# Earlier expert plan on TensorE and VectorE, its PSUM columns moved to bank 6, a re-cut tail of the tile loop, and attention added in two batches

A Trainium2 kernel in raw Bass, reviewed for correctness before it was run.

## The reference

~~~python
import numpy as np
import jax
import jax.numpy as jnp
def _softmax(x, axis=-1):
    return jax.nn.softmax(x, axis=axis)
def _gelu(x):
    return jax.nn.gelu(x, approximate=True)
def _silu(x):
    return jax.nn.silu(x)
def _sigmoid(x):
    return jax.nn.sigmoid(x)
def _layernorm(x, axis=-1, eps=1e-05):
    m = jnp.mean(x, axis=axis, keepdims=True)
    v = jnp.var(x, axis=axis, keepdims=True)
    return (x - m) / jnp.sqrt(v + eps)
def _scatter_add(tgt, idx, src, axis=0):
    return tgt.at[idx].add(src)
def _segment_sum(src, seg, n):
    return jax.ops.segment_sum(src, seg, n)
kernel_name = 'mk_prb_d1_jaxref_r8_678f8f'
def setup_inputs(seed: int=0):
    np.random.seed(seed)
    _w = jnp.asarray
    def _L0_attn_setup():
        import jax, jax.numpy as jnp
        import numpy as np
        B, T, H = (4, 512, 256)
        G_EPS = 0.5
        LN_EPS = 1e-05
        INIT_STD = 0.02
        def _g_log(x):
            return jnp.where(x >= 0, jnp.log(jax.nn.relu(x) + G_EPS), -jax.nn.softplus(-x))
        key = jax.random.key(seed)
        ks = jax.random.split(key, 4)
        return {'hidden_states': jax.random.normal(ks[0], (B, T, H), jnp.float32), 'W_z': jax.random.normal(ks[1], (H, H), jnp.float32) * INIT_STD, 'b_z': jnp.zeros((H,), jnp.float32), 'W_h': jax.random.normal(ks[2], (H, H), jnp.float32) * INIT_STD, 'b_h': jnp.zeros((H,), jnp.float32), 'ln_w': jnp.ones((H,), jnp.float32), 'ln_b': jnp.zeros((H,), jnp.float32), 'h0': jax.random.normal(ks[3], (H,), jnp.float32) * INIT_STD}
    _L0_attn_in = _L0_attn_setup()
    def _L0_ffn_setup():
        import jax, jax.numpy as jnp
        import numpy as np
        NUM_EXPERTS = 8
        TOP_K = 2
        HIDDEN = 256
        FFN = 704
        BATCH, SEQ = (2, 128)
        key = jax.random.key(seed)
        ks = jax.random.split(key, 5)
        scale = 0.02
        hidden_states = jax.random.normal(ks[0], (BATCH, SEQ, HIDDEN), dtype=jnp.float32)
        w_gate = jax.random.normal(ks[1], (NUM_EXPERTS, HIDDEN), dtype=jnp.float32) * scale
        w1 = jax.random.normal(ks[2], (NUM_EXPERTS, FFN, HIDDEN), dtype=jnp.float32) * scale
        w2 = jax.random.normal(ks[3], (NUM_EXPERTS, HIDDEN, FFN), dtype=jnp.float32) * scale
        w3 = jax.random.normal(ks[4], (NUM_EXPERTS, FFN, HIDDEN), dtype=jnp.float32) * scale
        return {'hidden_states': hidden_states, 'w_gate': w_gate, 'w1': w1, 'w2': w2, 'w3': w3}
    _L0_ffn_in = _L0_ffn_setup()
    _d = {'L0_attn_hidden_states': _L0_attn_in['hidden_states'], 'L0_attn_W_z': _L0_attn_in['W_z'], 'L0_attn_b_z': _L0_attn_in['b_z'], 'L0_attn_W_h': _L0_attn_in['W_h'], 'L0_attn_b_h': _L0_attn_in['b_h'], 'L0_attn_ln_w': _L0_attn_in['ln_w'], 'L0_attn_ln_b': _L0_attn_in['ln_b'], 'L0_attn_h0': _L0_attn_in['h0'], 'L0_ffn_w_gate': _L0_ffn_in['w_gate'], 'L0_ffn_w1': _L0_ffn_in['w1'], 'L0_ffn_w2': _L0_ffn_in['w2'], 'L0_ffn_w3': _L0_ffn_in['w3']}
    _x0 = _d['L0_attn_hidden_states']
    _d['L0_attn_hidden_states'] = jax.random.normal(jax.random.fold_in(jax.random.key(seed), 1), (2, 1024, 256), dtype=_x0.dtype)
    del _x0
    return _d
def reference(L0_attn_hidden_states, L0_attn_W_z, L0_attn_b_z, L0_attn_W_h, L0_attn_b_h, L0_attn_ln_w, L0_attn_ln_b, L0_attn_h0, L0_ffn_w_gate, L0_ffn_w1, L0_ffn_w2, L0_ffn_w3):
    def _L0_attn_ref(hidden_states, W_z, b_z, W_h, b_h, ln_w, ln_b, h0):
        import jax, jax.numpy as jnp
        import numpy as np
        B, T, H = (4, 512, 256)
        G_EPS = 0.5
        LN_EPS = 1e-05
        INIT_STD = 0.02
        def _g_log(x):
            return jnp.where(x >= 0, jnp.log(jax.nn.relu(x) + G_EPS), -jax.nn.softplus(-x))
        Bc, Tc, Hc = hidden_states.shape
        k = hidden_states @ W_z.T + b_z
        log_z = -jax.nn.softplus(-k)
        log_coeffs = -jax.nn.softplus(k)
        log_tilde_h = _g_log(hidden_states @ W_h.T + b_h)
        log_h0 = jnp.broadcast_to(_g_log(h0), (Bc, 1, Hc))
        log_values = jnp.concatenate([log_h0, log_z + log_tilde_h], axis=1)
        a_star = jnp.pad(jnp.cumsum(log_coeffs, axis=-1), ((0, 0), (1, 0), (0, 0)))
        log_h = a_star + jax.lax.cumlogsumexp(log_values - a_star, axis=1)
        log_h = (log_h - log_h.mean()) / jnp.std(log_h, ddof=1)
        h = jnp.exp(log_h)[:, 1:, :]
        x = h + hidden_states
        mu = x.mean(axis=-1, keepdims=True)
        var = x.var(axis=-1, keepdims=True)
        return (x - mu) * jax.lax.rsqrt(var + LN_EPS) * ln_w + ln_b
    def _L0_ffn_ref(hidden_states, w_gate, w1, w2, w3):
        import jax, jax.numpy as jnp
        import numpy as np
        NUM_EXPERTS = 8
        TOP_K = 2
        HIDDEN = 256
        FFN = 704
        BATCH, SEQ = (2, 128)
        B, S, D = hidden_states.shape
        x = hidden_states.reshape(-1, D)
        router_logits = x @ w_gate.T
        routing_weights = jax.nn.softmax(router_logits.astype(jnp.float32), axis=-1)
        routing_weights, selected_experts = jax.lax.top_k(routing_weights, TOP_K)
        routing_weights = routing_weights / jnp.sum(routing_weights, axis=-1, keepdims=True)
        routing_weights = routing_weights.astype(x.dtype)
        out = jnp.zeros_like(x)
        for e in range(NUM_EXPERTS):
            expert_weight = jnp.sum(routing_weights * (selected_experts == e), axis=-1, keepdims=True)
            h = jax.nn.silu(x @ w1[e].T) * (x @ w3[e].T)
            out = out + h @ w2[e].T * expert_weight
        return out.reshape(B, S, D)
    x = L0_attn_hidden_states
    xn = _layernorm(x, axis=-1)
    x = x + _L0_attn_ref(xn, L0_attn_W_z, L0_attn_b_z, L0_attn_W_h, L0_attn_b_h, L0_attn_ln_w, L0_attn_ln_b, L0_attn_h0) + _L0_ffn_ref(xn, L0_ffn_w_gate, L0_ffn_w1, L0_ffn_w2, L0_ffn_w3)
    return x
_drawn_inputs = setup_inputs
def setup_inputs(seed=0):
    import zlib
    import numpy as np
    out = dict(_drawn_inputs(seed))
    spreads = {'L0_attn_b_z': (0.0, 1.18),
     'L0_attn_b_h': (0.0, 0.939),
     'L0_attn_ln_w': (1.0, 0.2),
     'L0_attn_ln_b': (0.0, 0.389)}
    factors = {'L0_attn_h0': 64.0,
     'L0_ffn_w_gate': 6.286,
     'L0_ffn_w1': 5.52,
     'L0_ffn_w2': 5.451,
     'L0_ffn_w3': 5.452,
     'L0_attn_W_h': 6.592}
    for name, (base, spread) in spreads.items():
        noise = np.random.default_rng([zlib.crc32(name.encode()), seed]).standard_normal(out[name].shape)
        drawn = base * np.exp(spread * noise) if base else spread * noise
        out[name] = jnp.asarray(drawn.astype(out[name].dtype))
    for name, factor in factors.items():
        out[name] = (out[name] * factor).astype(out[name].dtype)
    return out
~~~

## The kernel before

This version passed the check below.

Parts that the change does not touch are left out, as marked.

~~~python
import concourse.bass as bass
from concourse import mybir
from contextlib import ExitStack
P = 128
B, T, D = 2, 1024, 256
NTOK = B * T
NT = NTOK // P
Q = D // P
E, F = 8, 704
NTILES = (2 * NTOK + E * (P - 1)) // P
ORDER = (0, 2, 1, 3)
AT = (0, 0, 1, 2)
DEEP = 4
NCOL = -(-NTILES // DEEP) * DEEP + DEEP
LOOP = 4
SURE = 2 * NTOK // P + 1
FULL = F // P
HC = FULL + 1
TAIL = F - FULL * P
W13 = Q * 2 * F
WMAIN = W13 + FULL * D
WALL = WMAIN + D
LOADS = 5 * 16
PARTS_OF_H = 4
PIECES = 4
WP = WALL // PIECES
SMALL = [("wg", Q * E), ("bias", 2 * Q), ("h0", Q), ("wzh", Q * 2 * D), ("ln", 2 * D)]
FIRST = Q * E + 3 * Q
CH = 512
NCH = NTOK // CH
LN_EPS = 1e-5
NSTAT = B * (T + 1) * D
XD = D + 2
PARTS = [(0, 256), (256, 512), (512, F)]
SPLIT = 512
WARM = 96
FILL = 8
LAST_FILL = 12
BIG = 3.0e38
def build_program(nc, x, small, w_main, w_tail, out, xn_dram):
    fp32, f32r, i32 = mybir.dt.float32, mybir.dt.float32r, mybir.dt.int32
    u32, bf16 = mybir.dt.uint32, mybir.dt.bfloat16
    ALU, ACT, AX = mybir.AluOpType, mybir.ActivationFunctionType, mybir.AxisListType
    ds = bass.ds
    ctx = ExitStack()
    with ctx:
        def sb(name, shape, dt=fp32):
            return ctx.enter_context(nc.sbuf_tensor(name, shape, dt))
        def sem(name):
            return ctx.enter_context(nc.semaphore(name))
        xrow = sb("xrow", [P, NT, XD])
        xn = xrow[:, :, 0:D]
        xnT_M = sb("xnT_M", [P, 2 * NTOK])
        xnT = xnT_M[:, :].rearrange("p (q n) -> p q n", q=Q)
        M = xnT_M[:, :].rearrange("p (g t) -> p g t", g=4)
        U = sb("U", [P, 2 * NTOK])
        Ug = U[:, :].rearrange("p (g t) -> p g t", g=4)
        A = sb("A", [P, 2 * NTOK])
# ... lines 59 to 64 left out
        def grid(v):
            return v.rearrange("p (q n) -> p q n", q=Q)
        def chunk_of(v, c):
            return grid(v[:, :])[:, :, c * CH:(c + 1) * CH]
        nns = [grid(tmp[:, 2 + c, :]) for c in range(NCH)]
        l2s = [grid(tmp[:, c, :]) for c in range(2)] + nns[2:]
        g_h = tflat[:, 0:F]
# ... lines 72 to 76 left out
        xT = sb("xT", [P, 2, 2, D], f32r)
        onehot_tile = hT[:, :, :].rearrange("p a n -> p (a n)")[:, 0:2 * NT * NCOL]
        onehot_pos = xT[:, :, :, :].rearrange("p a b n -> p a (b n)")
        work = sb("work", [P, DEEP * (XD + D)])
# ... lines 81 to 124 left out
        def ut(cols):
            at[0] += cols
            return work[:, at[0] - cols:at[0]]
        logit = ut(NT * E)
        t_a, t_b, hot1, hot2, slots = (ut(NT * E) for _ in range(5))
# ... lines 130 to 136 left out
        thr = ut(E * NT)
        dtab, dpad, dtok = (ut(NCOL) for _ in range(3))
        pad_row = ut(NCOL)
        hflat = hst[:, :]
        ht_at = [0]
        def pt(cols):
            ht_at[0] += cols
            return hflat[:, ht_at[0] - cols:ht_at[0]]
        cmp8 = pt(NCOL * E)
        ntile, tend, tstart, last = (pt(E) for _ in range(4))
        when = pt(3 * (E - 1))
        plan_f, eid_f = pt(NCOL + 1), pt(NCOL)
        PS = ctx.enter_context(nc.psum_tensor("PS", [P, 8 * 512], fp32))
        up_wide = PS[:, 0:2 * 512].rearrange("p (n m c) -> p n m c", n=2, m=2)
        w1_ps = [up_wide[:, :, 0, :], PS[:, 2 * 512:2 * 512 + F - SPLIT]]
        w3_ps = [up_wide[:, :, 1, :], PS[:, 2 * 512 + F - SPLIT:2 * 512 + 2 * (F - SPLIT)]]
        sls = [sl[:, 0:SPLIT].rearrange("p (n c) -> p n c", n=2), sl[:, SPLIT:F]]
        g_hs = [g_h[:, 0:SPLIT].rearrange("p (n c) -> p n c", n=2), g_h[:, SPLIT:F]]
        hT_ps = PS[:, 3 * 512:3 * 512 + HC * P]
        xT_ps = PS[:, 5 * 512:5 * 512 + D].rearrange("p (q n) -> p q n", q=Q)
        y_ps = PS[:, 6 * 512:6 * 512 + D]
        stat_ps = PS[:, 7 * 512:7 * 512 + 4]
        tr_ps = PS[:, 7 * 512:8 * 512]
        cumh_ps = PS[:, 7 * 512:8 * 512]
        xT0_ps, xT1_ps = (PS[:, b * 512:b * 512 + D].rearrange("p (q n) -> p q n", q=Q) for b in (7, 6))
        k_ps = PS[:, 0:2 * CH]
        yh_ps = PS[:, 2 * CH:4 * CH]
        cum_ps = PS[:, 4 * CH:6 * CH]
        rank_ps = PS[:, 6 * 512:6 * 512 + NT * E]
        tot_ps = PS[:, 6 * 512 + 128:6 * 512 + 128 + NT * E]
        table_ps = PS[:, 6 * 512 + 256:6 * 512 + 256 + NCOL]
        plan_ps = PS[0:1, 7 * 512 + D:7 * 512 + D + 2 * NCOL]
        logit_ps = PS[:, 7 * 512:7 * 512 + NT * E]
        warm_ps = PS[:, 7 * 512 + 256:7 * 512 + 256 + P]
        s_x = [sem(f"x_loaded{g}") for g in range(8)]
        s_small = sem("small_inputs_loaded")
        s_large = sem("projections_loaded")
        s_raw = sem("expert_loaded")
        s_const = sem("constants_made")
        s_pool = sem("pool_steps")
        s_dve = sem("dve_steps")
        s_act = sem("act_steps")
        s_xn = sem("xn_tiles_by_pool_ready")
        s_xo = sem("xn_tiles_by_act_ready")
        s_xnd = sem("xn_stored")
        s_xtr = sem("xn_transposed")
        s_xnT = sem("xnT_ready")
# ... lines 184 to 195 left out
        s_ab = sem("attention_added")
        s_col = sem("plan_columns_ready")
        s_row = sem("plan_rows_ready")
        s_eid = sem("tile_experts_ready")
        s_ctl = sem("tile_plan_ready")
        s_zin = sem("gap_ready")
# ... lines 202 to 261 left out
        block = ctx.enter_context(nc.Block())
        def hold(eng, s, value):
            eng.wait_ge(s, value)
            eng.nop(nofuse=True)
        def tail(eng, tile, end=None, drain=None):
            used = eng.value_load(tiles[0:1, 0:1], min_val=SURE, max_val=NTILES)
            def nest(j):
# ... lines 269 to 307 left out
        def _(pool):
            n = [0]
            def step(ins):
                n[0] += 1
                ins.then_inc(s_pool, 1)
                pool.wait_ge(s_pool, n[0])
            pool.memset(ident[:, :], 0.0).then_inc(s_const, 1)
            pool.memset(ones[:, :], 1.0).then_inc(s_const, 1)
            pool.memset(tri[:, :], 1.0).then_inc(s_const, 1)
# ... lines 317 to 326 left out
            pool.iota(iota_c[:, :], [[1, P]], base=0, channel_multiplier=0,
                      allow_small_or_imprecise_dtypes=True).then_inc(s_const, 1)
            pool.iota(id_f.rearrange("p (k t) -> p k t", k=2), [[NTOK, 2], [P, NT]], base=1, channel_multiplier=1,
                      allow_small_or_imprecise_dtypes=True).then_inc(s_const, 1)
            pool.iota(pad_row, [[0, NCOL]], base=NTOK + 1, channel_multiplier=1,
                      allow_small_or_imprecise_dtypes=True).then_inc(s_const, 1)
            pool.memset(eps[:, :], LN_EPS).then_inc(s_const, 1)
            pool.wait_ge(s_const, 13)
# ... lines 335 to 341 left out
            def gather(j):
                if j >= DEEP:
                    pool.wait_ge(s_xt, j - DEEP + 1)
                    pool.wait_ge(s_ws, j - DEEP + 1)
                k = j % DEEP
                pool.indirect_dma_start(xg[:, k, :], None, xn_dram,
# ... lines 348 to 355 left out
            def scatter(j, parts):
                rows_added(j, parts)
                pool.wait_ge(s_y, j + 2)
                pool.indirect_dma_start(out, bass.IndirectOffsetOnAxis(sidx[:, j:j + 1], 0),
                                        ysb[:, j % DEEP, :], None, compute_op=ALU.add).then_inc(s_st, 16)
            def add_attention(j, before, parts):
                pool.wait_ge(s_p2, 4 * parts)
                rows_added(j, before)
                for m in range(before, parts):
                    pool.dma_start(out[4 * m * P:4 * (m + 1) * P, :].rearrange("(t p) d -> p t d", p=P),
                                   xn[:, 4 * m:4 * m + 4, :], accum_op=ALU.add).then_inc(s_ab, 16)
            def split_due(before, j):
                done = pool.value_load(plan[0:1, ds(j + 1, 1)], min_val=0, max_val=PIECES * (E - 1))
                with pool.If(before < done):
                    with pool.Fori(before, done) as p:
                        part = pool.snap(p % PIECES * WP)
                        hold(pool, s_hi, p + (PIECES + 1))
                        lo, hi = (wslot(p // PIECES + 1, n, part) for n in (1, 0))
                        pool.tensor_tensor(lo, raw[:, ds(part, WP)], hi.bitcast(fp32), ALU.subtract).then_inc(s_w, 1)
                return done
            for j in range(DEEP + 1):
                gather(j)
            pool.wait_ge(s_idx, 1)
            pool.wait_ge(s_ctl, 1)
            split_due(0, 0)
            def tile(i, u, done=None, parts=PARTS_OF_H, split_first=False):
                j = LOOP * i + (1 + u)
                if j + DEEP < NTILES:
                    gather(j + DEEP)
                if done is None:
                    done = pool.value_load(plan[0:1, ds(j, 1)], min_val=0, max_val=PIECES * (E - 1))
                if split_first:
                    done = split_due(done, j)
                scatter(j - 1, parts)
                return done if split_first else split_due(done, j)
            added = 0
            for i in range(8):
                done = pool.value_load(plan[0:1, ds(LOOP * i + 1, 1)], min_val=0, max_val=PIECES * (E - 1))
                for u in range(LOOP):
                    j = LOOP * i + 1 + u
                    before = added
                    if j in (28, 30, 32):
                        added = j // 2 - 12
                        add_attention(j - 1, before, added)
                    done = tile(i, u, done, added, added > before)
            def drain(j):
                if j + DEEP < NTILES:
                    pool.wait_ge(s_gt[j % DEEP], 16 * ((j + DEEP) // DEEP + 1))
            def end(used):
                for k in range(DEEP):
                    pool.wait_ge(s_gt[k], 16 * len(range(k, SURE + DEEP, DEEP)))
                pool.tensor_copy(scol[:, 0:1], sidx[:, ds(used - 1, 1)]).then_inc(s_sc, 1)
                pool.wait_ge(s_sc, 1)
                pool.wait_ge(s_ab, 16 * PARTS_OF_H)
                whole = pool.value_load(tiles_whole[0:1, 0:1], min_val=SURE - 1, max_val=NTILES - 1)
                hold(pool, s_st, whole * 16)
                hold(pool, s_y, used + 1)
                pool.indirect_dma_start(out, bass.IndirectOffsetOnAxis(scol[:, 0:1], 0),
                                        hst[:, 0:D], None, compute_op=ALU.add).then_inc(s_st, 16)
                hold(pool, s_st, 16 * used)
            tail(pool, tile, end, drain)
        @block.scalar
        def _(act):
            for g in range(1, 8, 2):
                if g == 5:
                    act.dma_start(small_sb[:, 0:FIRST], small[:, 0:FIRST]).then_inc(s_small, 16)
                act.dma_start(xn[:, 2 * g:2 * g + 2, :],
                              x[256 * g:256 * (g + 1), :].rearrange("(t p) d -> p t d", p=P)).then_inc(s_x[g], 16)
            act.dma_start(small_sb[:, FIRST:], small[:, FIRST:]).then_inc(s_large, 16)
            act.wait_ge(s_const, 13)
# ... lines 426 to 440 left out
            def evacuate(m):
                act.wait_ge(s_xtr, m + 1)
                act.activation(xnT[:, :, 2 * P * m:2 * P * (m + 1)].rearrange("p q (t n) -> p t q n", t=2),
                               PS[:, (4 + m % 2) * 512:(5 + m % 2) * 512].rearrange("p (t q n) -> p t q n", t=2, q=Q),
                               ACT.Copy).then_inc(s_xnT, 1)
            def k_part(c):
                act.wait_ge(s_kp, c + 1)
                for q in range(Q):
                    act.activation(chunk_of(U, c)[:, q, :], k_ps[:, q * CH:(q + 1) * CH], ACT.Identity,
                                   bias=bias_sb[:, 0, q:q + 1]).then_inc(s_kb, 1)
            def k_log(c):
                l1 = chunk_of(A, c)
                act.wait_ge(s_kb, 2 * c + 2)
                chain(act.activation(l1, chunk_of(U, c), ACT.Abs))
                chain(act.activation(l1, l1, ACT.Exp, scale=-1.0))
                act.activation(l1, l1, ACT.Ln, bias=1.0).then_inc(s_l1, 1)
            def h_part(c):
                act.wait_ge(s_k, c + 1)
                for sign, dst, b in ((1.0, chunk_of(xnT_M, c), bias_sb[:, 1, :]), (-1.0, nns[c], nbias[:, :])):
                    for q in range(Q):
                        act.activation(dst[:, q, :], yh_ps[:, q * CH:(q + 1) * CH], ACT.Relu,
                                       scale=sign, bias=b[:, q:q + 1]).then_inc(s_yr, 1)
            def h_log(c):
                act.wait_ge(s_yr, 4 * c + 4)
                act.activation(chunk_of(xnT_M, c), chunk_of(xnT_M, c), ACT.Ln, scale=2.0, bias=1.0).then_inc(s_l3, 1)
            def h_exp(c):
                act.wait_ge(s_yr, 4 * c + 4)
                if c >= 2:
                    act.wait_ge(s_uc[c], 1)
# ... lines 470 to 500 left out
            def x_hi(j, slot, src=xT_ps):
                act.wait_ge(s_xt, j + 1)
                act.activation(xT[:, slot, 0, :].rearrange("p (q n) -> p q n", q=Q), src, ACT.Copy).then_inc(s_xhi, 1)
            def row_weight(j):
                k = j % DEEP
                act.wait_ge(s_gt[k], 16 * (j // DEEP + 1))
                act.activation(wrow[:, j:j + 1], xg[:, k, D:D + 1], ACT.Identity, scale=first_pick[:, j:j + 1],
                               bias=xg[:, k, D + 1:D + 2]).then_inc(s_ws, 1)
# ... lines 509 to 524 left out
            def h_hi(j):
                act.wait_ge(s_ht, j + 1)
                act.wait_ge(s_dn, j + 0)
                act.activation(hT[:, 0, :], hT_ps, ACT.Copy).then_inc(s_hhi, 1)
            def silu(j):
                for n in range(2):
                    act.wait_ge(s_up, 2 * j + (n + 1))
                    act.activation(sls[n], w1_ps[n], ACT.Silu).then_inc(s_silu, 1)
            def split_due(before, j):
                done = act.value_load(plan[0:1, ds(j + 1, 1)], min_val=0, max_val=PIECES * (E - 1))
                with act.If(before < done):
# ... lines 536 to 543 left out
            act.wait_ge(s_ht, 1)
            act.activation(hT[:, 0, :], hT_ps, ACT.Copy).then_inc(s_hhi, 1)
            act.wait_ge(s_ctl, 1)
            split_due(0, 0)
            def y_copy(j):
                act.wait_ge(s_dn, j + 1)
                act.wait_ge(s_ws, j + 1)
                if j >= DEEP:
                    act.wait_ge(s_st, 16 * (j - DEEP + 1))
                act.activation(ysb[:, j % DEEP, :], y_ps, ACT.Copy, scale=wrow[:, j:j + 1]).then_inc(s_y, 1)
            def decay(r):
                act.wait_ge(s_D, r + 1)
# ... lines 556 to 605 left out
            def roots(j):
                if j == 18:
                    deviation()
                else:
                    row_deviations((j - 23) // 4)
            def tile(i, u, done=None, table=None, first=None, second=None):
                j = LOOP * i + (1 + u)
                silu(j)
# ... lines 614 to 629 left out
            for i in range(8):
                done = act.value_load(plan[0:1, ds(LOOP * i + 1, 1)], min_val=0, max_val=PIECES * (E - 1))
                for u in range(LOOP):
# ... lines 633 to 637 left out
                    else:
                        done = tile(i, u, done)
            def last_copy(used):
                hold(act, s_ws, used)
                act.activation(wrow[:, NCOL:NCOL + 1], wrow[:, ds(used - 1, 1)], ACT.Copy).then_inc(s_wl, 1)
                act.wait_ge(s_wl, 1)
                hold(act, s_dn, used)
                act.activation(hst[:, 0:D], y_ps, ACT.Copy, scale=wrow[:, NCOL:NCOL + 1]).then_inc(s_y, 1)
            tail(act, tile, last_copy)
        @block.vector
        def _(dve):
# ... lines 649 to 738 left out
            step(dve.tensor_copy(tile_f, slot_i[:, 2, :]))
            oh = onehot_tile.rearrange("p (s c) -> p s c", c=NCOL)
            step(dve.tensor_tensor(oh, iota_c[:, 0:NCOL].rearrange("p (a c) -> p a c", a=1).to_broadcast([P, 2 * NT, NCOL]),
                                   tile_f.rearrange("p (s a) -> p s a", a=1).to_broadcast([P, 2 * NT, NCOL]), ALU.is_equal))
            step(dve.tensor_tensor(oh, oh.bitcast(fp32), id_f.rearrange("p (s a) -> p s a", a=1)
                                   .to_broadcast([P, 2 * NT, NCOL]), ALU.mult))
            n_at = len(AT) - 1
            def plan_columns():
                here = id_f[:, 0:1]
                step(dve.tensor_scalar(cmp8[:, 0:E], tend, here, None, ALU.is_lt))
                dve.tensor_scalar(last, tend, -1.0, None, ALU.add)
                dve.tensor_scalar(tiles[:, :], tend[:, E - 1:E], float(SURE), None, ALU.max)
                when3 = when.rearrange("p (a e) -> p a e", a=n_at)
                for k, at in enumerate(AT[1:]):
                    dve.tensor_scalar(when3[:, k, 1:], tstart[:, 1:E - 1], float(at), None, ALU.add)
                    dve.tensor_scalar(when3[:, k, 0:1], tstart[:, 0:1], float(at), None, ALU.add)
                step(dve.tensor_reduce(eid_f[:, 0:1], cmp8[:, 0:E], AX.X, ALU.add))
                dve.tensor_scalar(plan_col[:, 0:1], eid_f[:, 0:1], float(E - 1), None, ALU.min)
                dve.tensor_scalar(tiles_whole[:, :], tiles[:, :], -1, None, ALU.add)
                step(dve.tensor_tensor(when3, when3, last[:, 0:E - 1].rearrange("p (a e) -> p a e", a=1)
                                       .to_broadcast([P, n_at, E - 1]), ALU.min))
                step(dve.tensor_scalar(when, when, here, None, ALU.is_lt))
                dve.tensor_reduce(plan_f[:, 0:1], when, AX.X, ALU.add)
                step(dve.tensor_reduce(plan_f[:, 1:2], when[:, 0:E - 1], AX.X, ALU.add))
                dve.tensor_tensor(plan_col[:, 1:2], plan_f[:, 0:1], plan_f[:, 1:2], ALU.add).then_inc(s_col, 1)
                dve.memset(plan[0:1, 0:1], 0)
            def plan_rows():
                dve.wait_ge(s_row, 1)
                dve.tensor_copy(eid[0:1, :], plan_ps[:, 0:NCOL])
                dve.tensor_copy(plan[0:1, 1:NCOL + 1], plan_ps[:, NCOL:2 * NCOL]).then_inc(s_ctl, 1)
                dve.wait_ge(s_ctl, 1)
                dve.sem_inc(s_eid, 1)
            for m in range(2 * NT // 4):
                if m >= 2:
                    dve.wait_ge(s_posu, m - 1)
                dve.tensor_tensor(onehot_pos[:, m % 2, :].rearrange("p (s c) -> p s c", c=P),
                                  iota_c[:, :].rearrange("p (a c) -> p a c", a=1).to_broadcast([P, 4, P]),
                                  pos_f[:, 4 * m:4 * m + 4].rearrange("p (s a) -> p s a", a=1).to_broadcast([P, 4, P]),
                                  ALU.is_equal).then_inc(s_pos, 1)
            dve.wait_ge(s_posu, 2 * NT // 4)
            step(dve.tensor_copy(dtab, table_ps))
            step(dve.scalar_tensor_tensor(dpad, dtab, 0.0, pad_row, ALU.is_equal, ALU.mult))
            step(dve.tensor_scalar(dtab, dtab, -1.0, None, ALU.add))
            step(dve.tensor_scalar(dtok, dtab, float(NTOK), float(-NTOK), ALU.is_ge, ALU.mult))
# ... lines 783 to 787 left out
            dve.wait_ge(s_idx, 1)
            u_steps, a_steps = [0] * NCH, [0] * NCH
            def u_step(c, ins):
                u_steps[c] += 1
# ... lines 792 to 807 left out
            def less_n(c):
                dve.wait_ge(s_yr, 4 * c + 4)
                u_wait(c)
                u_step(c, dve.tensor_tensor(chunk_of(U, c), chunk_of(U, c), nns[c], ALU.subtract))
# ... lines 812 to 833 left out
            def h_lo(j):
                dve.wait_ge(s_hhi, j + 1)
                dve.tensor_tensor(hT[:, 1, :], hT_ps, hT[:, 0, :].bitcast(fp32), ALU.subtract).then_inc(s_hlo, 1)
            def gate(j):
                for n in range(2):
                    dve.wait_ge(s_silu, 2 * j + (n + 1))
                    dve.tensor_tensor(g_hs[n], sls[n], w3_ps[n], ALU.mult).then_inc(s_g, 1)
            def run_max(r):
                g = ORDER[r]
# ... lines 843 to 913 left out
            def last_norm(m):
                for t in range(2 * m, 2 * m + 2):
                    ins = dve.scalar_tensor_tensor(xn[:, t, :], xn[:, t, :], mv[:, t, 0:1], lnwb[:, 0, :],
                                                   ALU.subtract, ALU.mult)
                ins.then_inc(s_p2, 1)
                dve.wait_ge(s_p2, 2 * m + 1)
                for t in range(2 * m, 2 * m + 2):
                    ins = dve.scalar_tensor_tensor(xn[:, t, :], xn[:, t, :], rstd[:, t:t + 1], lnwb[:, 1, :],
                                                   ALU.mult, ALU.add)
                ins.then_inc(s_p2, 1)
            softplus(0)
            softplus(1)
            plan_columns()
            add_cumsum(0)
            x_lo(0, 0, xT0_ps)
            less_l2(0)
            less_l2(1)
            add_cumsum(1)
            x_lo(1, 1, xT1_ps)
            softplus(2)
            dve.wait_ge(s_u0b, 2)
            step(dve.tensor_tensor(u0t[:, 5, :], u0t[:, 3, :], u0t[:, 4, :], ALU.subtract))
            for b in range(B):
                step(dve.tensor_tensor(u0[:, :].rearrange("p (q b) -> p q b", b=B)[:, :, b], u0t[:, 5, :],
                                       u0t[:, 0, :], ALU.add))
            gate(0)
            plan_rows()
            h_lo(0)
            add_l3(0)
            softplus(3)
            def between(j):
                if j == 1:
                    less_n(0)
                if j == 2:
                    less_n(2)
                if j in (4, 5, 6, 7):
                    add_half(j // 2, 1 - j % 2)
                if j == 3:
                    run_max(0)
                if j in (8, 9):
                    run_max(j - 6)
                if j in (10, 12):
# ... lines 956 to 960 left out
            def after(j):
# ... lines 962 to 997 left out
                if 24 <= j <= 31:
                    last_norm(j - 24)
            def tile(i, u, hooks=False):
                j = LOOP * i + (1 + u)
                gate(j)
# ... lines 1003 to 1014 left out
        def _(pe):
# ... lines 1016 to 1022 left out
            def project(c, mat, parts=(0, 1, 2, 3)):
                base = 2 * CH * mat
                if c and mat == 0:
                    pe.wait_ge(s_kb, 2 * c)
                if c and mat == 1:
                    pe.wait_ge(s_yr, 4 * c)
                for n in parts:
                    qo, q = n // Q, n % Q
# ... lines 1031 to 1033 left out
                if n == 3:
                    ins.then_inc(s_k if mat else s_kp, 1)
            def cumsum(c):
                pe.wait_ge(s_c, c + 1)
                if c:
                    pe.wait_ge(s_E, c)
                pe.matmul(cum_ps[:, 0:CH], tri[:, :], chunk_of(A, c)[:, 0, :], start=True, stop=True)
                pe.matmul(cum_ps[:, CH:2 * CH], ones[:, :], chunk_of(A, c)[:, 0, :], start=True, stop=False)
                pe.matmul(cum_ps[:, CH:2 * CH], tri[:, :], chunk_of(A, c)[:, 1, :], start=False,
                          stop=True).then_inc(s_cum, 1)
            def half_cumsum(c, q):
                n = 2 * (c - 2) + (1 - q)
# ... lines 1046 to 1048 left out
                if q:
                    pe.matmul(cumh_ps, ones[:, :], chunk_of(A, c)[:, 0, :], start=True, stop=False)
                pe.matmul(cumh_ps, tri[:, :], chunk_of(A, c)[:, q, :], start=(q == 0), stop=True).then_inc(s_cumh, 1)
            def logits(k):
                pe.wait_ge(s_xnT, k + 1)
# ... lines 1054 to 1058 left out
            for m in range(NT // 2):
                pe.wait_ge(s_xn, 3 * (m // 2) + (3 if m % 2 else 1))
                pe.wait_ge(s_xo, m // 2 + 1)
                if m >= 2:
                    pe.wait_ge(s_xnT, m - 1)
                for t in range(2):
                    for q in range(Q):
                        col = (4 + m % 2) * 512 + (t * Q + q) * P
                        ins = pe.transpose(PS[:, col:col + P], xn[:, 2 * m + t, q * P:(q + 1) * P], ident[:, :])
                ins.then_inc(s_xtr, 1)
                if m < 2:
                    warm(FILL)
                else:
                    if m == 2:
                        pe.wait_ge(s_large, 16)
# ... lines 1074 to 1080 left out
            pe.wait_ge(s_pick, 1)
            pe.matmul(rank_ps, tri_b[:, :], pick_b[:, :], start=True, stop=True)
            pe.matmul(tot_ps, ones_b[:, :], pick_b[:, :], start=True, stop=True).then_inc(s_rank, 1)
            project(1, 1)
            project(2, 0)
            project(2, 1)
            for m in range(2 * NT // 4):
                pe.wait_ge(s_pos, m + 1)
                for s in range(4):
                    r = 4 * m + s
                    ins = pe.matmul(table_ps, onehot_pos[:, m % 2, s * P:(s + 1) * P],
                                    onehot_tile[:, r * NCOL:(r + 1) * NCOL], start=(r == 0), stop=(r == 2 * NT - 1))
                ins.then_inc(s_posu, 1)
                if 3 <= m < 7:
                    project(3, 0, (m - 3,))
            def x_tile(j, k, val, dst=xT_ps):
                pe.wait_ge(s_gt[k], val)
                for q in range(Q):
                    ins = pe.transpose(dst[:, q, :], xg[:, k, q * P:(q + 1) * P], ident[:, :])
                ins.then_inc(s_xt, 1)
            project(3, 1)
            cumsum(0)
            x_tile(0, 0, 16, xT0_ps)
            x_tile(1, 1, 16, xT1_ps)
            cumsum(1)
            def either(e, products):
                if isinstance(e, int):
                    products(e % 2)
                    return
                with pe.If(e % 2 > 0):
                    products(1)
                with pe.Else():
                    products(0)
            def up(j, slot, e, late=None):
                pe.wait_ge(s_xlo, j + 1)
                hold(pe, s_w, PIECES * e + (PIECES - 1))
                def products(w):
                    for parts in ((0, 1), (2,)):
                        if late and 2 in parts:
                            late()
                        for q in range(Q):
                            for xpart, wpart in ((0, 0), (0, 1), (1, 0)):
                                for n in parts:
                                    at, cols = 512 * n, 2 * (PARTS[n][1] - PARTS[n][0])
                                    ins = pe.matmul(PS[:, at:at + cols], xT[:, slot, xpart, q * P:(q + 1) * P],
                                                    wbuf[:, w, wpart, q * 2 * F + at:q * 2 * F + at + cols],
                                                    start=(q == 0 and xpart == 0 and wpart == 0),
                                                    stop=(q == Q - 1 and xpart == 1))
                        ins.then_inc(s_up, 1)
                either(e, products)
            def down(j, e):
                pe.wait_ge(s_w, PIECES * e + PIECES)
                pe.wait_ge(s_y, j + 1)
                hold(pe, s_hhi, j + 1)
                def products(w):
                    for hpart, wparts in ((0, (0, 1)), (1, (0,))):
                        if hpart:
                            hold(pe, s_hlo, j + 1)
                        for c in range(HC):
                            for wpart in wparts:
                                ins = pe.matmul(y_ps, hT[:, hpart, c * P:(c + 1) * P],
                                                wbuf[:, w, wpart, W13 + c * D:W13 + (c + 1) * D],
                                                start=(c == 0 and hpart == 0 and wpart == 0),
                                                stop=(c == HC - 1 and hpart == 1))
                    ins.then_inc(s_dn, 1)
                either(e, products)
            def h_tile(j):
                for c in range(HC):
                    if c * P in (0, SPLIT):
                        pe.wait_ge(s_g, 2 * j + (2 if c else 1))
                    a = min(c * P, F - P)
                    ins = pe.transpose(hT_ps[:, c * P:(c + 1) * P], g_h[:, a:a + P], ident[:, :])
                ins.then_inc(s_ht, 1)
            pe.wait_ge(s_kb, 2 * NCH)
            up(0, 0, 0, lambda: pe.wait_ge(s_yr, 4 * NCH))
            pe.wait_ge(s_col, 1)
            for n in range(2):
                ins = pe.matmul(plan_ps[:, n * NCOL:(n + 1) * NCOL], plan_col[:, n:n + 1], ident[:, 0:NCOL], start=True, stop=True)
            ins.then_inc(s_row, 1)
            pe.wait_ge(s_E, 2)
            h_tile(0)
            pe.wait_ge(s_eid, 1)
            def expert(j):
                return pe.value_load(eid[0:1, ds(j, 1)], min_val=0, max_val=E - 1)
            r_before, r_e = pe.alloc_register("expert_before"), pe.alloc_register("expert")
            pe.reg_mov(r_before, 0)
            pe.reg_mov(r_e, expert(1))
            def sum_all(src, col, s_in, s_out):
                pe.wait_ge(s_in, 1)
                pe.matmul(stat_ps[:, col:col + 1], ones[:, :], src, start=True, stop=True).then_inc(s_out, 1)
            def h_back(m):
                pe.wait_ge(s_hx, 2 if m < 4 else 4)
                if m:
                    pe.wait_ge(s_p1, 3 * m - 2)
                for t in range(2):
                    for q in range(Q):
                        col, at = (t * Q + q) * P, q * NTOK + (2 * m + t) * P
                        ins = pe.transpose(tr_ps[:, col:col + P], A[:, at:at + P], ident[:, :])
                ins.then_inc(s_htr, 1)
            def between(j):
                if j in (4, 5, 6, 7):
                    half_cumsum(j // 2, 1 - j % 2)
                if 20 <= j <= 27:
                    h_back(j - 20)
            def behind(j):
                if j == 17:
                    sum_all(gs[:, 3:4], 0, s_mean_in, s_mean)
                if j == 18:
                    sum_all(gs[:, 7:8], 2, s_var_in, s_var)
            def tile(i, u, hooks=False):
                j = LOOP * i + (1 + u)
                before, e = (pe.snap(r, min_val=0, max_val=E - 1) for r in (r_before, r_e))
                up(j, (1 + u) % 2, e)
                if not isinstance(j, int) or j < NTILES - 1:
                    x_tile(j + 1, (2 + u) % DEEP, 16 * i + 16 * ((2 + u) // DEEP + 1))
                if hooks:
                    between(j)
                down(j - 1, before)
                if hooks:
                    behind(j)
                pe.reg_mov(r_before, e)
                pe.reg_mov(r_e, expert(j + 1))
                h_tile(j)
            for i in range(8):
                for u in range(LOOP):
                    tile(i, u, True)
            def last_down(used):
                warm(LAST_FILL)
                down(used - 1, pe.snap(r_before, min_val=0, max_val=E - 1))
            tail(pe, tile, last_down)
def kernel(**inputs):
    import numpy as _np
    import concourse.bacc as _bacc
    from concourse import mybir as _mybir
    from concourse.bass_utils import run_bass_kernel_spmd as _run
    a = {k: _np.ascontiguousarray(v) for k, v in inputs.items()}
    w1, w2, w3 = a["L0_ffn_w1"], a["L0_ffn_w2"], a["L0_ffn_w3"]
    up = _np.concatenate([w[:, a:b] for a, b in PARTS for w in (w1, w3)], 1).transpose(0, 2, 1).reshape(E, Q, P, 2 * F).transpose(0, 2, 1, 3)
    dn = w2.transpose(0, 2, 1)
    main = _np.concatenate([up.reshape(E, P, W13),
                            dn[:, 0:FULL * P].reshape(E, FULL, P, D).transpose(0, 2, 1, 3).reshape(E, P, FULL * D)], 2)
    zh = _np.stack([a["L0_attn_W_z"].T, a["L0_attn_W_h"].T], 1)
    small = {
        "wzh": zh.reshape(Q, P, 2, D).transpose(1, 0, 2, 3),
        "wg": a["L0_ffn_w_gate"].T.reshape(Q, P, E).transpose(1, 0, 2),
# ... lines 1226 to 1235 left out
    arrays = {k: _np.ascontiguousarray(v) for k, v in arrays.items()}
    nc = _bacc.Bacc("TRN2", target_bir_lowering=False, num_devices=1)
    f32 = _mybir.dt.float32
    args = [nc.dram_tensor(n, v.shape, f32, kind="ExternalInput").ap() for n, v in arrays.items()]
    args.append(nc.dram_tensor("out", [NTOK + P, D], f32, kind="ExternalOutput").ap())
    args.append(nc.dram_tensor("xn_dram", [NTOK, XD], f32).ap())
    build_program(nc, *args)
    r = _run(nc, [arrays], core_ids=[0])
    return r.results[0]["out"][0:NTOK].reshape(B, T, D)
~~~

## The change

The plan that gives each tile its expert is transposed into rows right after the first gathered tile is transposed. TensorE therefore knows the first experts before it starts `up(0)`, and the weight splitting can begin sooner. Tile 32 and every conditional tail tile are cut after `up` and the next `x_tile`, so the lower half of each tile runs on the far side of the branch and `last_half` finishes the remaining lower half before the last down projection. The attention rows are added in two batches of two instead of three batches. Fewer warm-up matmuls precede the last down projection, and the tile count less one is loaded ahead of the tail.

~~~diff
--- before.py
+++ after.py
@@ -34,9 +34,9 @@
 PARTS = [(0, 256), (256, 512), (512, F)]
 SPLIT = 512
 WARM = 96
 FILL = 8
-LAST_FILL = 12
+LAST_FILL = 6
 BIG = 3.0e38
 def build_program(nc, x, small, w_main, w_tail, out, xn_dram):
     fp32, f32r, i32 = mybir.dt.float32, mybir.dt.float32r, mybir.dt.int32
     u32, bf16 = mybir.dt.uint32, mybir.dt.bfloat16
@@ -164,9 +164,9 @@
         cum_ps = PS[:, 4 * CH:6 * CH]
         rank_ps = PS[:, 6 * 512:6 * 512 + NT * E]
         tot_ps = PS[:, 6 * 512 + 128:6 * 512 + 128 + NT * E]
         table_ps = PS[:, 6 * 512 + 256:6 * 512 + 256 + NCOL]
-        plan_ps = PS[0:1, 7 * 512 + D:7 * 512 + D + 2 * NCOL]
+        plan_ps = PS[0:1, 6 * 512 + D:6 * 512 + D + 2 * NCOL]
         logit_ps = PS[:, 7 * 512:7 * 512 + NT * E]
         warm_ps = PS[:, 7 * 512 + 256:7 * 512 + 256 + P]
         s_x = [sem(f"x_loaded{g}") for g in range(8)]
         s_small = sem("small_inputs_loaded")
@@ -393,22 +393,22 @@
                 done = pool.value_load(plan[0:1, ds(LOOP * i + 1, 1)], min_val=0, max_val=PIECES * (E - 1))
                 for u in range(LOOP):
                     j = LOOP * i + 1 + u
                     before = added
-                    if j in (28, 30, 32):
-                        added = j // 2 - 12
+                    if j in (28, 32):
+                        added += 2
                         add_attention(j - 1, before, added)
                     done = tile(i, u, done, added, added > before)
             def drain(j):
                 if j + DEEP < NTILES:
                     pool.wait_ge(s_gt[j % DEEP], 16 * ((j + DEEP) // DEEP + 1))
+            whole = pool.value_load(tiles_whole[0:1, 0:1], min_val=SURE - 1, max_val=NTILES - 1)
             def end(used):
                 for k in range(DEEP):
                     pool.wait_ge(s_gt[k], 16 * len(range(k, SURE + DEEP, DEEP)))
                 pool.tensor_copy(scol[:, 0:1], sidx[:, ds(used - 1, 1)]).then_inc(s_sc, 1)
                 pool.wait_ge(s_sc, 1)
                 pool.wait_ge(s_ab, 16 * PARTS_OF_H)
-                whole = pool.value_load(tiles_whole[0:1, 0:1], min_val=SURE - 1, max_val=NTILES - 1)
                 hold(pool, s_st, whole * 16)
                 hold(pool, s_y, used + 1)
                 pool.indirect_dma_start(out, bass.IndirectOffsetOnAxis(scol[:, 0:1], 0),
                                         hst[:, 0:D], None, compute_op=ALU.add).then_inc(s_st, 16)
@@ -763,8 +763,9 @@
                 dve.tensor_tensor(plan_col[:, 1:2], plan_f[:, 0:1], plan_f[:, 1:2], ALU.add).then_inc(s_col, 1)
                 dve.memset(plan[0:1, 0:1], 0)
             def plan_rows():
                 dve.wait_ge(s_row, 1)
+                dve.wait_ge(s_xt, 2)
                 dve.tensor_copy(eid[0:1, :], plan_ps[:, 0:NCOL])
                 dve.tensor_copy(plan[0:1, 1:NCOL + 1], plan_ps[:, NCOL:2 * NCOL]).then_inc(s_ctl, 1)
                 dve.wait_ge(s_ctl, 1)
                 dve.sem_inc(s_eid, 1)
@@ -925,8 +926,9 @@
             softplus(1)
             plan_columns()
             add_cumsum(0)
             x_lo(0, 0, xT0_ps)
+            plan_rows()
             less_l2(0)
             less_l2(1)
             add_cumsum(1)
             x_lo(1, 1, xT1_ps)
@@ -936,9 +938,8 @@
             for b in range(B):
                 step(dve.tensor_tensor(u0[:, :].rearrange("p (q b) -> p q b", b=B)[:, :, b], u0t[:, 5, :],
                                        u0t[:, 0, :], ALU.add))
             gate(0)
-            plan_rows()
             h_lo(0)
             add_l3(0)
             softplus(3)
             def between(j):
@@ -1100,8 +1101,12 @@
                 ins.then_inc(s_xt, 1)
             project(3, 1)
             cumsum(0)
             x_tile(0, 0, 16, xT0_ps)
+            pe.wait_ge(s_col, 1)
+            for n in range(2):
+                ins = pe.matmul(plan_ps[:, n * NCOL:(n + 1) * NCOL], plan_col[:, n:n + 1], ident[:, 0:NCOL], start=True, stop=True)
+            ins.then_inc(s_row, 1)
             x_tile(1, 1, 16, xT1_ps)
             cumsum(1)
             def either(e, products):
                 if isinstance(e, int):
@@ -1127,45 +1132,44 @@
                                                     start=(q == 0 and xpart == 0 and wpart == 0),
                                                     stop=(q == Q - 1 and xpart == 1))
                         ins.then_inc(s_up, 1)
                 either(e, products)
-            def down(j, e):
+            def down(j, e, count=None):
+                count = j + 1 if count is None else count
                 pe.wait_ge(s_w, PIECES * e + PIECES)
-                pe.wait_ge(s_y, j + 1)
-                hold(pe, s_hhi, j + 1)
+                pe.wait_ge(s_y, count)
+                hold(pe, s_hhi, count)
                 def products(w):
                     for hpart, wparts in ((0, (0, 1)), (1, (0,))):
                         if hpart:
-                            hold(pe, s_hlo, j + 1)
+                            hold(pe, s_hlo, count)
                         for c in range(HC):
                             for wpart in wparts:
                                 ins = pe.matmul(y_ps, hT[:, hpart, c * P:(c + 1) * P],
                                                 wbuf[:, w, wpart, W13 + c * D:W13 + (c + 1) * D],
                                                 start=(c == 0 and hpart == 0 and wpart == 0),
                                                 stop=(c == HC - 1 and hpart == 1))
                     ins.then_inc(s_dn, 1)
                 either(e, products)
-            def h_tile(j):
+            def h_tile(j, both=None):
+                if both is not None:
+                    hold(pe, s_g, both)
                 for c in range(HC):
-                    if c * P in (0, SPLIT):
+                    if both is None and c * P in (0, SPLIT):
                         pe.wait_ge(s_g, 2 * j + (2 if c else 1))
                     a = min(c * P, F - P)
                     ins = pe.transpose(hT_ps[:, c * P:(c + 1) * P], g_h[:, a:a + P], ident[:, :])
                 ins.then_inc(s_ht, 1)
-            pe.wait_ge(s_kb, 2 * NCH)
-            up(0, 0, 0, lambda: pe.wait_ge(s_yr, 4 * NCH))
-            pe.wait_ge(s_col, 1)
-            for n in range(2):
-                ins = pe.matmul(plan_ps[:, n * NCOL:(n + 1) * NCOL], plan_col[:, n:n + 1], ident[:, 0:NCOL], start=True, stop=True)
-            ins.then_inc(s_row, 1)
-            pe.wait_ge(s_E, 2)
-            h_tile(0)
-            pe.wait_ge(s_eid, 1)
             def expert(j):
                 return pe.value_load(eid[0:1, ds(j, 1)], min_val=0, max_val=E - 1)
             r_before, r_e = pe.alloc_register("expert_before"), pe.alloc_register("expert")
             pe.reg_mov(r_before, 0)
+            pe.wait_ge(s_eid, 1)
             pe.reg_mov(r_e, expert(1))
+            pe.wait_ge(s_kb, 2 * NCH)
+            up(0, 0, 0, lambda: pe.wait_ge(s_yr, 4 * NCH))
+            pe.wait_ge(s_E, 2)
+            h_tile(0)
             def sum_all(src, col, s_in, s_out):
                 pe.wait_ge(s_in, 1)
                 pe.matmul(stat_ps[:, col:col + 1], ones[:, :], src, start=True, stop=True).then_inc(s_out, 1)
             def h_back(m):
@@ -1186,29 +1190,47 @@
                 if j == 17:
                     sum_all(gs[:, 3:4], 0, s_mean_in, s_mean)
                 if j == 18:
                     sum_all(gs[:, 7:8], 2, s_var_in, s_var)
-            def tile(i, u, hooks=False):
+            def tile(i, u, hooks=False, whole=True):
                 j = LOOP * i + (1 + u)
                 before, e = (pe.snap(r, min_val=0, max_val=E - 1) for r in (r_before, r_e))
                 up(j, (1 + u) % 2, e)
                 if not isinstance(j, int) or j < NTILES - 1:
                     x_tile(j + 1, (2 + u) % DEEP, 16 * i + 16 * ((2 + u) // DEEP + 1))
                 if hooks:
                     between(j)
+                if not whole:
+                    return
                 down(j - 1, before)
                 if hooks:
                     behind(j)
                 pe.reg_mov(r_before, e)
                 pe.reg_mov(r_e, expert(j + 1))
                 h_tile(j)
             for i in range(8):
                 for u in range(LOOP):
-                    tile(i, u, True)
-            def last_down(used):
+                    tile(i, u, True, LOOP * i + u < SURE - 2)
+            def tail_tile(i, u):
+                j = LOOP * i + (1 + u)
+                lower_half(j - 1)
+                before, e = (pe.snap(r, min_val=0, max_val=E - 1) for r in (r_before, r_e))
+                up(j, (1 + u) % 2, e)
+                if j < NTILES - 1:
+                    x_tile(j + 1, (2 + u) % DEEP, 16 * i + 16 * ((2 + u) // DEEP + 1))
+            def lower_half(j):
+                down(j - 1, pe.snap(r_before, min_val=0, max_val=E - 1))
+                pe.reg_mov(r_before, pe.snap(r_e, min_val=0, max_val=E - 1))
+                pe.reg_mov(r_e, expert(j + 1))
+                h_tile(j)
+            whole = pe.value_load(tiles_whole[0:1, 0:1], min_val=SURE - 1, max_val=NTILES - 1)
+            def last_half(used):
+                down(whole - 1, pe.snap(r_before, min_val=0, max_val=E - 1), whole)
+                pe.reg_mov(r_before, pe.snap(r_e, min_val=0, max_val=E - 1))
+                h_tile(0, 2 * used)
                 warm(LAST_FILL)
                 down(used - 1, pe.snap(r_before, min_val=0, max_val=E - 1))
-            tail(pe, tile, last_down)
+            tail(pe, tail_tile, last_half)
 def kernel(**inputs):
     import numpy as _np
     import concourse.bacc as _bacc
     from concourse import mybir as _mybir
~~~

## The check

The check is the build for the chip, then a run in the instruction-level simulator with its race detector on. The run must end, and the outputs must be finite and agree with the reference within bounds. The ways it can end:

A. it passes
B. a data race: two accesses to the same memory (SBUF, PSUM or DRAM) that nothing orders, a PSUM bank conflict among them
C. a semaphore race: a wait that different increments can meet, or an increment or clear that is not ordered with a wait and can change what the wait sees
D. deadlock or hang: instructions wait on each other for ever, whether the build finds the cycle, the simulator stops, or the run times out
E. NaN or inf turns up in an output or on the way
F. wrong values: finite, but they differ from the reference by more than the check allows
G. a read of memory that was never written or still holds another tile's data, or an access out of bounds
H. the build refuses the kernel: no space, an operand or instruction that the hardware rules do not allow, or a check of the builder such as low-precision accumulation
I. the chip stops the program with an error

## The review, before the run

Constants: NTILES = 39, NCOL = 44, SURE = 33. `used` lies in 33..39 and `whole` in 32..38.

**Bank 6 (least trusted).** `plan_ps` now takes columns 256..343 of bank 6. `table_ps` is 256..299, and `rank_ps`, `tot_ps`, `xT1_ps` and `y_ps` lie in 0..255.
- PE write against the old table: DVE runs `tensor_copy(dtab, table_ps)` long before `plan_columns` raises `s_col`, and PE waits `s_col` first. Safe.
- PE `x_tile(1)` writes the bank that DVE reads: `dve.wait_ge(s_xt, 2)` orders the read after it. PE's next writes are `cumsum(1)` (banks 4 and 5), then it stops at `pe.wait_ge(s_eid, 1)`. `y_ps` therefore cannot touch bank 6 before the plan is copied out.
- Written bits: both plan matmuls are complete start/stop groups, and the transposes do not accumulate. No partial sum is open.
- ACT `x_hi(1, ..., xT1_ps)` and DVE `plan_rows` both become ready at `s_xt >= 2`, and nothing shown orders them. The bytes are disjoint and both only read. The Trainium skill's PSUM page counts two reading engines on one bank and quadrant as a collision on silicon. A detector that demands a write in each conflicting pair would let it through. Waiting for `s_xhi >= 2` would have closed it.

**Deadlock in the prologue.** PE order is `cumsum(0)`, `x_tile(0)`, wait `s_col`, plan matmuls, `x_tile(1)`, `cumsum(1)`, wait `s_eid`. DVE order is `softplus(0)`, `softplus(1)`, `plan_columns`, `add_cumsum(0)`, `x_lo(0)`, `plan_rows`.
- `s_col` needs only the two softplus steps. `add_cumsum(0)` needs `cumsum(0)`, already issued. `x_lo(0)` needs `x_hi(0)`, hence `x_tile(0)`, also issued.
- `plan_rows` needs `s_row` and `x_tile(1)`, both before PE's `s_eid` wait. `cumsum(1)` needs `s_c` 2 and `s_E` 1, both raised earlier in DVE order.
- A cycle would need ACT to place `x_hi(1)` before `k_log(1)`. That order is hidden, but DVE's sequence, with `x_lo(1)` much later, argues against it.

**Tail registers and counts.** Tile j = 32 has `LOOP * i + u` = 31, not below SURE - 2 = 31, so it stops after `up(32)` and `x_tile(33)`. `r_before` = e31 and `r_e` = e32.
- used = 33: `down(31, e31)` with count `whole` = 32; `h_tile` waits `s_g >= 66` = 2·32+2; `r_before` becomes e32; the last `down` counts 33. Correct.
- used = 34: `lower_half(32)` does `down(31, e31)`, loads expert 33, then `h_tile(32)`. After `up(33)`, `last_half` does `down(32, e32)` with count 33, `h_tile` with `s_g >= 68`, then `down(33, e33)`. Correct.
- The skipped `behind(32)` hook holds nothing: it acts only at 17 and 18, and `between` still runs.
- The PE instruction order equals the old one, so ACT and DVE see the same `s_dn`, `s_ht` and `s_up` sequence. `hT_ps` reuse stays guarded by the `s_hhi` and `s_hlo` holds inside `down`.

**`tiles_whole`.** DVE writes it before the later `step` waits and before `s_ctl` and `s_eid`. Pool has waited on `s_ctl` and PE on `s_eid`. Its bounds 32..38 match.

**Attention batches.** j = 28 needs `s_p2 >= 8`, met by `last_norm(3)` at j = 27. j = 32 needs 16, met at j = 31. `before`/`added` run 0→2→4, so all four parts are issued once and `s_ab` reaches 64. `rows_added` still stands between scatters and these accumulates on `out`.

**Other.** `warm(LAST_FILL)` stays at the same point in bank 7. Numerics, dtypes and shapes do not change. `plan` and `eid` are written earlier, but every reader waits on `s_ctl` or `s_eid`.

Chances: A 66%, B 18%, C 3%, D 7%, E 1%, F 2%, G 1%, H 2%, I 0%.

Forecast: A

## The result

The version failed with a data race.

~~~text
PsumBankConflict: PSUM bank conflict (core 0): DVE READ(PS) and the earlier Activation READ(PS) both use PSUM bank 6, partitions 0-31, and nothing orders them: the earlier instruction is Activation instruction #67 and engine DVE is only synchronized with Activation instructions through #66. Two engines may not access one 2048-byte PSUM bank within the same 32-partition quadrant at the same time, reads included and whether or not their bytes overlap (here partitions 0-127 on Activation and 0-0 on DVE): the bank is one single-ported RAM per partition and the hardware does not arbitrate. On trn2 the NEFF runs to completion and NRT reports TRAINIUM_NC_ERROR_TYPE_PSUM_COLLISION (NRT_EXEC_COMPLETED_WITH_ERR, code 1004), a colliding read can return corrupted data and a colliding Activation or DVE write is mostly dropped; measured for every pairing of a PE write, an Activation read or write and a DVE read or write in one block, clean across quadrants and across banks. Order the two with a semaphore wait, or put them on different banks. (neuron-cc's scheduler fences such pairs, in a pass concourse does not run; Tile serializes the accesses to each PSUM bank.)
Prior Instruction I-3015 : ACT Activation wait:S[x_tile_transposed]>=2 out=[dt.float32r@xT_set+512:[[1024, 128], [1, 256]]] in=[dt.float32@PS_set+3072:[[4096, 128], [1, 256]], 0, 1, 0] func=ActivationFunctionType.Copy  update:S[x_hi_ready]++1
Current Instruction I-6006 : DVE TensorCopy wait:S[x_tile_transposed]>=2 out=[dt.int32@eid_set:[[44, 1], [1, 44]]] in=[dt.float32@PS_set+3328:[[4096, 1], [1, 44]]] 
~~~

## The repair

A later version passed the same check. Against the failing version:

~~~diff
--- before.py
+++ after.py
@@ -758,19 +758,19 @@
                 step(dve.tensor_tensor(when3, when3, last[:, 0:E - 1].rearrange("p (a e) -> p a e", a=1)
                                        .to_broadcast([P, n_at, E - 1]), ALU.min))
                 step(dve.tensor_scalar(when, when, here, None, ALU.is_lt))
                 dve.tensor_reduce(plan_f[:, 0:1], when, AX.X, ALU.add)
                 step(dve.tensor_reduce(plan_f[:, 1:2], when[:, 0:E - 1], AX.X, ALU.add))
                 dve.tensor_tensor(plan_col[:, 1:2], plan_f[:, 0:1], plan_f[:, 1:2], ALU.add).then_inc(s_col, 1)
                 dve.memset(plan[0:1, 0:1], 0)
             def plan_rows():
                 dve.wait_ge(s_row, 1)
-                dve.wait_ge(s_xt, 2)
+                dve.wait_ge(s_xhi, 2)
                 dve.tensor_copy(eid[0:1, :], plan_ps[:, 0:NCOL])
                 dve.tensor_copy(plan[0:1, 1:NCOL + 1], plan_ps[:, NCOL:2 * NCOL]).then_inc(s_ctl, 1)
                 dve.wait_ge(s_ctl, 1)
                 dve.sem_inc(s_eid, 1)
             for m in range(2 * NT // 4):
                 if m >= 2:
                     dve.wait_ge(s_posu, m - 1)
                 dve.tensor_tensor(onehot_pos[:, m % 2, :].rearrange("p (s c) -> p s c", c=P),
                                   iota_c[:, :].rearrange("p (a c) -> p a c", a=1).to_broadcast([P, 4, P]),
~~~

## Why

**The fault.** The change moves the plan columns into the bank of the second tile's transposed rows, and reads them there before ScalarE is known to have finished with that bank.

- `plan_ps = PS[0:1, 6 * 512 + D:6 * 512 + D + 2 * NCOL]` starts at column 6·512 + 256 = 3328. It was in bank 7 before.
- `xT1_ps` is the second of the views built with `for b in (7, 6)`, so it starts at column 6·512 = 3072 and covers 256 columns. It ends where `plan_ps` begins: the bytes are disjoint, the bank is the same.
- `plan_rows()` is now called between `x_lo(0, 0, xT0_ps)` and `x_lo(1, 1, xT1_ps)` instead of after `gate(0)`. It gains `dve.wait_ge(s_xt, 2)`.

**Order of events.** On TensorE, `x_tile(0, ...)`, the plan matmuls and `x_tile(1, 1, 16, xT1_ps)` follow one another. The last raises `s_xt` to 2.

That one increment releases two readers of bank 6. ScalarE's `x_hi` for tile 1 has `act.wait_ge(s_xt, j + 1)`, so it waits for 2 and then copies out `xT1_ps`. VectorE waits for the same 2 and copies `plan_ps` into `eid`.

The message shows exactly this pair. The ScalarE instruction reads `PS_set+3072` and writes `xT_set+512`, which is slot 1 of `xT` (one slot is 2·256 columns). The VectorE instruction reads `PS_set+3328` and writes `eid_set`. Both carry `wait:S[x_tile_transposed]>=2`.

The new wait orders VectorE's read behind TensorE's write, but says nothing about ScalarE. VectorE knew of ScalarE instructions through #66 only, and the read is #67. ScalarE uses partitions 0-127 and VectorE partition 0, so they meet in the quadrant 0-31.

**The repair.** One line changes: `dve.wait_ge(s_xt, 2)` becomes `dve.wait_ge(s_xhi, 2)`. `x_hi` raises `s_xhi` once per tile, so 2 means that the copy of tile 1 has completed.

The `s_xt` order is not lost, because that copy itself waits for `s_xt >= 2`. TensorE's transposes into bank 6 are therefore finished as well. The later copy into `plan` follows in the same engine behind the same wait. This is a real cure: the two reads can no longer overlap. It does not merely hide the pair from the detector.

The wait adds no deadlock, since the repaired version passed. The repair touches nothing else, so the other parts stand as they were in a version that passed: the shorter `LAST_FILL`, the two attention batches, the hoisted `whole`, the tail cut after `up`, and the earlier `s_eid` wait on TensorE.

**Not settled.** The ScalarE line that calls `x_hi` for tile 1 and the body of `x_lo` are left out. It is therefore not shown which ScalarE instruction #66 is. The earlier version had `plan_ps` in bank 7 and called `plan_rows` after `gate(0)`, which waits on ScalarE's `s_silu`; where the `x_hi` calls stand relative to `silu(0)` in ScalarE's order is not shown. Whether a different bank for `plan_ps` would also do was not run.

## On a chip

It can do harm whenever the two copies overlap, which can happen because one increment releases both. The Trainium skill's PSUM page reports that a ScalarE read with a VectorE read on one bank and quadrant raised the collision error in every measured execute, disjoint columns included, and that colliding readers mostly get wrong data. Here that could spoil the expert numbers in `eid` or tile 1's `xT`; this kernel itself was not run on a chip.

## The review in hindsight

The review named the cause and chose another letter. Under bank 6 it found the exact pair, said that "nothing shown orders them", and even gave the later repair: "Waiting for `s_xhi >= 2` would have closed it."

The step that went wrong is "A detector that demands a write in each conflicting pair would let it through." That was a supposition about the tool, made without evidence. The PSUM page the review had just cited counts reads against reads, whatever their columns. The detector's message states the same rule.

The suspicion was left open by the code and set aside on that supposition, with 18% on B. Three visible lines, beside the wait for `s_xt` 2 in `plan_rows`, pointed to B, although the ScalarE call of `x_hi` for tile 1 and the body of `x_lo` are left out: `xT1_ps` in bank 6, the wait `s_xt >= j + 1` in `x_hi`, and `plan_rows()` placed before `x_lo(1, 1, xT1_ps)`. The other closings, on the tail counts and the attention batches, agree with the repaired run.

## What to carry to other kernels

When a PSUM view moves to another bank, list every engine that touches that bank around the new place, readers included, and find a wait between each pair of accesses by different engines. Disjoint columns do not help: two reads by ScalarE and VectorE in one bank and quadrant already conflict when nothing orders them. Two engines that wait for the same producer count are ordered by that wait against the producer and not against each other; wait on the other reader's completion semaphore, which here also covers the producer.
